# A change to a kernel

A Trainium2 kernel in Tile for eight cores. Each change is traced through the code before it is run; then its result is given, and at the end why.

## The inputs

From the reference program:

~~~python
kernel_name = 'mk_macaron_d1_jaxref_r8_c379bd'
~~~

The reference program's inputs, by name, type and shape, before any split over the cores:

~~~text
L0_attn_x: bfloat16 [8, 256, 128]
L0_attn_qkv_w: bfloat16 [384, 128]
L0_attn_proj_w: bfloat16 [128, 128]
L0_attn_proj_b: bfloat16 [128]
L0_attn_slopes: bfloat16 [16]
L0_ffn_router_w: bfloat16 [128, 8]
L0_ffn_w1: bfloat16 [8, 128, 352]
L0_ffn_v1: bfloat16 [8, 128, 352]
L0_ffn_w2: bfloat16 [8, 352, 128]
L0_ffn_bias: bfloat16 [128]
~~~

## The kernel

This version passes the check below.

~~~python
import numpy as np
import ml_dtypes
import concourse.bass as bass
import concourse.tile as tile
from concourse import mybir
from concourse.masks import make_identity
from concourse.libnrt import PhysicalAddress, logical_to_physical_core_id
from concourse.kernels.custom_comms.operand import get_peer_info
F32 = mybir.dt.float32
F16 = mybir.dt.float16
BF = mybir.dt.bfloat16
U32 = mybir.dt.uint32
I32 = mybir.dt.int32
ACT = mybir.ActivationFunctionType
ALU = mybir.AluOpType
AX = mybir.AxisListType
NCORE = 8
N = 256
C = 128
H = 16
HD = 8
E = 8
F = 352
THR = 160.0
NCH = E * F // 128
ORDER_1 = """
U0 U1 E0 U2 U3 w512 t0 U4 E2 U5 E4 U6 c0 E1 gP4 gD2 E3 gD0 V0 V5 gD1 E5 V4 fD0 gP3 U7
E6 V1 pD5 C4 U8 V8 gP6 E7 fD1 Y0 U9 E8 fD4 U10 E9 V9 qD5 gP7 V10 pD8 E10 Y5 V3 C10 gD9 Y1
qP8 fD3 V7 C9 Y4 V2 C7 pD10 Y3 fD9 h0 C2 V6 qP10 fD7 Y8 C6 Y9 fD2 Y7 Y2 fD6 Y10 Y6 """
ORDER_2 = """
U0 U1 E0 V0 U2 E1 V1 pD0 t0 E2 U3 pD1 V3 E3 U4 V4 c0 E4 V2 pD3 gP2 U5 C4 V5 qD1 U6
E5 qD3 U7 qP0 fD2 Y1 E6 U8 E7 Y3 pD5 U9 gP4 E8 V9 gD6 Y0 E9 gD7 Y2 gD8 U10 C9 qP5 V8 fD4
E10 V6 gD9 V7 fD8 C6 Y4 gP10 V10 C7 fD9 Y5 Y8 fD6 C10 Y9 fD7 Y6 fD10 Y7 Y10 """
def input_shard_spec():
    return {"L0_attn_x": (("core_a", "core_b", "hbm"), None, None)}
def _consts():
    ident = np.eye(128, dtype=np.float32)
    sel = np.zeros((128, 128), np.float32)
    selr = np.zeros((128, 128), np.float32)
    for r in range(128):
        j, d = (r % 32) // HD, r % HD
        sel[r, 32 * j + d] = 1.0
        if d >= 4:
            selr[r, 32 * j + d - 4] = -1.0
        else:
            selr[r, 32 * j + d + 4] = 1.0
    a_ = np.arange(128)[:, None]
    b_ = np.arange(128)[None, :]
    d_qk = np.minimum(b_ - a_, 0).astype(np.float32)
    d_kq = np.minimum(a_ - b_, 0).astype(np.float32)
    hsel = np.zeros((128, H), np.float32)
    hsel[np.arange(128), np.arange(128) // HD] = 1.0
    pos = np.arange(N)
    late = (pos >= 128).astype(np.float32)
    early = 1.0 - late
    arow = np.zeros((4, 32, 2, N), np.float32)
    arow[:, 0, 0] = late
    arow[:, 1, 1] = pos * early
    arow[:, 2, 0] = -pos * late
    arow[:, 3, 1] = early
    arow[:, 4, 1] = -1.0
    smask = np.zeros((4, 32, 4, 32), np.float32)
    aone = np.zeros((4, 32, 4, 32), np.float32)
    smask[:, 0, :, 8] = 8.0
    aone[:, 1, :, 8] = 1.0
    aone[:, 2, :, 9] = 1.0
    smask[:, 3, :, 9] = 8.0
    aone[:, 4, :, 10] = 1.0
    cb = np.concatenate([ident, sel, selr, d_qk, d_kq, hsel, arow.reshape(128, 512), smask.reshape(128, 128),
                         aone.reshape(128, 128)], axis=1).astype(ml_dtypes.bfloat16)
    inv = 1.0 / 10000.0 ** (np.arange(0, HD, 2, dtype=np.float32) / HD)
    fr = np.arange(N, dtype=np.float32)[:, None] * inv[None, :]
    cos = np.cos(fr).T
    sin = np.sin(fr).T
    rows = np.arange(128) % 4
    sc = HD ** -0.5
    trig = np.stack([cos[rows] * sc, cos[rows], sin[rows] * sc, sin[rows]], axis=1)
    trig = np.ascontiguousarray(trig.reshape(128, 4 * N)).astype(np.float32)
    return cb, trig
def kernel(tc, ins, outs):
    nc = tc.nc
    out = outs[0]
    x_in = ins["L0_attn_x"]
    cb_np, trig_np = _consts()
    cb_d = nc.inline_tensor(cb_np, name="cb_tab")
    trig_d = nc.inline_tensor(np.ascontiguousarray(trig_np[:, 0:2 * N]), name="trig_tab")
    trs_d = nc.inline_tensor(trig_np[:, 2 * N:].astype(np.float16), name="trs_tab")
    with tc.sbuf_pool(name="w", bufs=1) as wp, tc.tile_pool(name="dr", bufs=1, space=bass.MemoryType.DRAM) as dp, tc.sbuf_pool(name="s", bufs=2) as sp, \
         tc.psum_pool(name="pm", bufs=1) as pm, \
         tc.manual_schedule():
        xb = wp.tile([128, 2, C], BF, name="xb")
        nc.sync.dma_start(out=xb[:], in_=x_in[0].rearrange("(i p) d -> p i d", p=128))
        w1 = wp.tile([128, E * F], BF, name="w1")
        v1 = wp.tile([128, E * F], BF, name="v1")
        w2 = wp.tile([128, NCH, C], BF, name="w2")
        rw = wp.tile([128, E], BF, name="rw")
        nc.scalar.dma_start(out=rw[:], in_=ins["L0_ffn_router_w"][:, :])
        nc.sync.dma_start(out=w1[:].rearrange("d (e f) -> d e f", e=E), in_=ins["L0_ffn_w1"].rearrange("e d f -> d e f"))
        nc.sync.dma_start(out=v1[:].rearrange("d (e f) -> d e f", e=E), in_=ins["L0_ffn_v1"].rearrange("e d f -> d e f"))
        nc.sync.dma_start(out=w2[:], in_=ins["L0_ffn_w2"].rearrange("e f d -> (e f) d").rearrange("(p c) d -> p c d", c=NCH))
        bias = wp.tile([128, 2, C], BF, name="bias")
        nc.sync.dma_start(out=bias[:, 0, :], in_=ins["L0_ffn_bias"][None, :].broadcast_to([128, C]))
        nc.sync.dma_start(out=bias[:, 1, :], in_=ins["L0_attn_proj_b"][None, :].broadcast_to([128, C]))
        slc = wp.tile([H, 1], BF, name="slc")
        nc.sync.dma_start(out=slc[:], in_=ins["L0_attn_slopes"][:, None], allow_slow_non_contiguous=True)
        qw = wp.tile([128, 3, C], BF, name="qw")
        nc.sync.dma_start(out=qw[:], in_=ins["L0_attn_qkv_w"].rearrange("(t p) c -> p t c", p=128))
        pw = wp.tile([128, C], BF, name="pw")
        nc.sync.dma_start(out=pw[:], in_=ins["L0_attn_proj_w"][:, :])
        cb = wp.tile([128, cb_np.shape[1]], BF, name="cb")
        nc.sync.dma_start(out=cb[:], in_=cb_d[:, :])
        trig = wp.tile([128, 2 * N], F32, name="trig")
        nc.sync.dma_start(out=trig[:], in_=trig_d[:, :])
        trs = wp.tile([128, 2 * N], F16, name="trs")
        nc.sync.dma_start(out=trs[:], in_=trs_d[:, :])
        idb = wp.tile([128, 128], BF, name="idb")
        make_identity(nc, idb[:])
        c16 = wp.tile([128, 128], F16, name="c16")
        make_identity(nc, c16[:])
        id16 = c16[:]
        iot = wp.tile([128, 2, E], F32, name="iot")
        nc.gpsimd.iota(iot[:], pattern=[[0, 2], [1, E]], base=0, channel_multiplier=0, allow_small_or_imprecise_dtypes=True)
        slp = wp.tile([128, H], BF, name="slp")
        nc.scalar.dma_start(out=slp[:], in_=ins["L0_attn_slopes"][None, :].broadcast_to([128, H]))
        ident = cb[:, 0:128]
        sel = cb[:, 128:256]
        selr = cb[:, 256:384]
        d_qk = cb[:, 384:512]
        d_kq = cb[:, 512:640]
        hsel = cb[:, 640:656]
        arow = cb[:, 656:1168]
        smask = cb[:, 1168:1296]
        aone = cb[:, 1296:1424]
        nc.scalar.preload_act_table_set("natural_log_exp_and_others")
        junk = wp.tile([128, 512], BF, name="junk")
        nc.vector.memset(junk[:], 0.0)
        ones = wp.tile([128, 1], BF, name="ones")
        nc.vector.memset(ones[:], 1.0)
        epsc = wp.tile([128, 1], F32, name="epsc")
        nc.vector.memset(epsc[:], 1e-5)
        def warm(k, n=512, pool=pm, tag="m"):
            if not k:
                return
            wt = pool.tile([128, 512], F32, tag=tag, name="warm")
            for _ in range(k):
                nc.tensor.matmul(out=wt[:, 0:n], lhsT=junk[:, 0:128], rhs=junk[:, 0:n], start=True, stop=True)
        hb = wp.tile([128, 1, C], F32, name="hb")
        xpre1 = wp.tile([128, 2, C], F32, name="xpre1")
        sl8 = wp.tile([128, H], F32, name="sl8")
        sI = wp.tile([128, H, 128], BF, name="sI")
        alhs = wp.tile([128, 4, 32], BF, name="alhs")
        neg = wp.tile([H, 1], BF, name="neg")
        wT = wp.tile([128, 3, 128], BF, name="wT")
        wP = wp.tile([128, 4, 128], BF, name="wP")
        pwp = wp.tile([128, H, 32], BF, name="pwp")
        M = wp.tile([128, 2, 128], BF, name="M")
        V = wp.tile([128, 2, H, 32], BF, name="V")
        ones32 = wp.tile([128, 32], BF, name="ones32")
        mean = wp.tile([128, 128], BF, name="mean")
        idf = wp.tile([128, 128], F32, name="idf")
        rwc = wp.tile([128, E], F32, name="rwc")
        rws = wp.tile([128, 2, E], BF, name="rws")
        nc.vector.memset(mean[:], 0.5 / C)
        nc.vector.memset(V[:], 0.0)
        nc.vector.memset(pwp[:], 0.0)
        nc.vector.memset(M[:], 0.0)
        nc.vector.memset(ones32[:], 1.0)
        make_identity(nc, idf[:])
        def scaled_ident(a, b):
            nc.gpsimd.tensor_tensor(out=sI[:, a:b, :], in0=id16.rearrange("p (o k) -> p o k", o=1).broadcast_to([128, b - a, 128]),
                                    in1=sl8[:, a:b].rearrange("p (h o) -> p h o", o=1).broadcast_to([128, b - a, 128]), op=ALU.mult)
        def pool_0():
            nc.gpsimd.tensor_scalar(out=sl8[:], in0=slp[:], scalar1=8.0, scalar2=None, op0=ALU.mult)
            scaled_ident(0, 4)
        def pool_2():
            nc.gpsimd.tensor_scalar(out=hb[:], in0=bias[:, 0:1, :], scalar1=0.5, scalar2=None, op0=ALU.mult)
            nc.gpsimd.tensor_tensor(out=xpre1[:], in0=xb[:], in1=hb[:].broadcast_to([128, 2, C]), op=ALU.add)
        def pool_3():
            for g in range(4):
                r = slice(32 * g, 32 * g + 32)
                nc.gpsimd.tensor_tensor(out=alhs[r], in0=smask[r].rearrange("p (h r) -> p h r", r=32),
                                        in1=slp[r, 4 * g:4 * g + 4].rearrange("p (h o) -> p h o", o=1).broadcast_to([32, 4, 32]), op=ALU.mult)
            nc.gpsimd.tensor_tensor(out=alhs[:], in0=alhs[:], in1=aone.rearrange("p (h r) -> p h r", r=32), op=ALU.add)
            nc.gpsimd.tensor_scalar(out=neg[:], in0=slc[:], scalar1=0.0, scalar2=None, op0=ALU.is_lt)
            scaled_ident(4, H)
        def centred_router(rm):
            nc.vector.scalar_tensor_tensor(out=rwc[:], in0=rw[:], scalar=0.5, in1=rm[:], op0=ALU.mult, op1=ALU.subtract)
            nc.vector.tensor_copy(out=rws[:, 0, :], in_=rwc[:])
            nc.vector.tensor_tensor(out=rws[:, 1, :], in0=rwc[:], in1=rws[:, 0, :], op=ALU.subtract)
        def layernorm_T(xt, dst, after_rstd, nwarm, pe_work=None):
            st = sp.tile([128, 2, 6], F32, tag="st", name="st")
            mv = sp.tile([128, 2, 2], F32, tag="mv", name="mv")
            rstd = sp.tile([128, 2], F32, tag="rstd", name="rstd")
            xn = sp.tile([128, 2, C], F16, tag="xn", name="xn")
            for i in range(2):
                nc.vector.bn_stats(out=st[:, i, :], in_=xt[:, i, :])
            for i in range(2):
                nc.vector.bn_aggr(out=mv[:, i, :], in_=st[:, i, :])
            lnv = sp.tile([128, 2], F32, tag="lnv", name="lnv")
            nc.scalar.activation(out=lnv[:], in_=mv[:, :, 1], func=ACT.Ln, bias=epsc[:])
            nc.scalar.activation(out=rstd[:], in_=lnv[:], func=ACT.Exp, scale=-0.5)
            after_rstd()
            if nwarm:
                warm(nwarm)
            if pe_work:
                pe_work()
            ps = pm.tile([128, 2, 128], F16, tag="m", name="lnT")
            for i in range(2):
                nc.vector.tensor_scalar(out=xn[:, i, :], in0=xt[:, i, :], scalar1=mv[:, i, 0:1], scalar2=rstd[:, i:i + 1],
                                        op0=ALU.subtract, op1=ALU.mult)
                nc.tensor.transpose(out=ps[:, i, :], in_=xn[:, i, :], identity=id16)
            warm(1, 512, tag="y")
            nc.vector.tensor_copy(out=dst[:].rearrange("p (i t) -> p i t", i=2), in_=ps[:])
        vec, pool = nc.vector, nc.gpsimd
        def small(name, dt=F32, shape=(128, 2, E)):
            return sp.tile(list(shape), dt, tag=name, name=name)
        def norm(xs, xr, xdt, lg, router=None, rows=None, copy_rows=None, warms=(0, 0, 0)):
            r = {n: small(n) for n in ("mx", "z", "mk", "mk2", "th", "den", "rden", "ez", "num")}
            st, mv, rstd, lnv = small("st", shape=(128, 2, 6)), small("mv", shape=(128, 2, 2)), small("rstd", shape=(128, 2)), small("lnv", shape=(128, 2))
            xn, ix = small("xn", F16, (128, 2, C)), small("ix", U32)
            xnT = r["xnT"] = sp.tile([128, N], F16, tag="xnT", name="xnT")
            for i in range(2):
                vec.bn_stats(out=st[:, i, :], in_=xs[i])
            for i in range(2):
                vec.bn_aggr(out=mv[:, i, :], in_=st[:, i, :])
            if router:
                router()
            xrT = small("xrT" + str(xdt), xdt, (128, 2, 128))
            if xdt == F32:
                nc.scalar.copy(out=xrT[:], in_=xr)
            else:
                vec.tensor_copy(out=xrT[:], in_=xr)
            nc.scalar.activation(out=lnv[:], in_=mv[:, :, 1], func=ACT.Ln, bias=epsc[:])
            nc.scalar.activation(out=rstd[:], in_=lnv[:], func=ACT.Exp, scale=-0.5)
            nc.scalar.preload_act_table_set("gelu_and_others")
            parts = [rwc[:]] if xdt == F32 else [rws[:, 0, :], rws[:, 1, :]]
            warm(warms[0], 256)
            for i in range(2):
                for k, part in enumerate(parts):
                    nc.tensor.matmul(out=lg[:, i, :], lhsT=xrT[:, i, :], rhs=part, start=(i == 0 and k == 0), stop=(i == 1 and k == len(parts) - 1),
                                     skip_group_check=True)
            if copy_rows:
                warm(1)
                warm(1, 384)
                copy_rows()
            lnT = pm.tile([128, 2, 128], F16, tag="m", name="lnT")
            for i in range(2):
                vec.tensor_scalar(out=xn[:, i, :], in0=(rows or xs)[i], scalar1=mv[:, i, 0:1], scalar2=rstd[:, i:i + 1],
                                  op0=ALU.subtract, op1=ALU.mult)
                nc.tensor.transpose(out=lnT[:, i, :], in_=xn[:, i, :], identity=id16)
            warm(warms[1], warms[2], *warms[3:])
            mx, z, mk, mk2 = r["mx"], r["z"], r["mk"], r["mk2"]
            for i in range(2):
                vec.max(out=mx[:, i, :], in_=lg[:, i, :])
            for i in range(2):
                vec.max_index(out=ix[:, i, :], in_max=mx[:, i, :], in_values=lg[:, i, :])
            vec.tensor_tensor(out=z[:], in0=lg[:], in1=mx[:, :, 0:1].broadcast_to([128, 2, E]), op=ALU.subtract)
            vec.tensor_copy(out=xnT[:].rearrange("p (i t) -> p i t", i=2), in_=lnT[:])
            r["rstd"] = rstd
            vec.tensor_tensor(out=mk[:], in0=iot[:], in1=ix[:, :, 0:1].broadcast_to([128, 2, E]), op=ALU.is_equal)
            vec.tensor_tensor(out=mk2[:], in0=iot[:], in1=ix[:, :, 1:2].broadcast_to([128, 2, E]), op=ALU.is_equal)
            vec.tensor_tensor(out=mk[:], in0=mk[:], in1=mk2[:], op=ALU.add)
            return r
        def ffn(r, xpre, dst, pf, order, hooks):
            nb = NCH // 2
            up, vp, gs, vb, mid, hs = ([None] * nb for _ in range(6))
            xnT = r["xnT"]
            G = sp.tile([128, N], BF, tag="G", name="G")
            Gb = G[:].rearrange("p (o t) -> p o t", o=1).broadcast_to([128, 2, N])
            gx = small("gx", F16, (128, 2, E, 16))
            sm, rs = small("sm", shape=(128, 2)), small("rs", shape=(128, 2))
            th, den, rden, ez, num, mk = (r[n] for n in ("th", "den", "rden", "ez", "num", "mk"))
            y, Gp = [None, None], []
            def up_proj(w, b):
                t = pf.tile([128, 2, N], F32, tag="f", name="u")
                for k in range(2):
                    nc.tensor.matmul(out=t[:, k, :], lhsT=w[:, 2 * b + k::NCH], rhs=xnT[:], start=(k == 0), stop=True, skip_group_check=True)
                return t
            def half(name):
                return sp.tile([128, 2, N], BF, tag=name, name=name, bufs=nb)
            def times(eng, name, a, b):
                t = half(name)
                eng.tensor_tensor(out=t[:], in0=a, in1=b, op=ALU.mult)
                return t
            def v(b):
                return vp[b][:] if vb[b] is None else vb[b][:]
            for i in range(2):
                nc.scalar.activation(out=th[:, i, :], in_=r["z"][:, i, :], func=ACT.Tanh, scale=r["rstd"][:, i:i + 1])
            vec.tensor_scalar(out=den[:], in0=th[:], scalar1=-1.0, scalar2=1.0, op0=ALU.mult, op1=ALU.add)
            vec.scalar_tensor_tensor(out=num[:], in0=th[:], scalar=1.0, in1=mk[:], op0=ALU.add, op1=ALU.mult)
            vec.reciprocal(out=rden[:], in_=den[:])
            vec.tensor_tensor(out=gx[:], in0=num[:].rearrange("p i (e o) -> p i e o", o=1).broadcast_to([128, 2, E, 16]),
                              in1=rden[:].rearrange("p i (e o) -> p i e o", o=1).broadcast_to([128, 2, E, 16]), op=ALU.mult)
            vec.scalar_tensor_tensor(out=ez[:], in0=th[:], scalar=1.0, in1=rden[:], op0=ALU.add, op1=ALU.mult)
            ys = [o for o in order if o[0] == "Y"]
            ds = [o for o in order if o[1] == "D"]
            for o in order:
                kind, b = o[0], int(o[2:] if o[1] in "DP" else o[1:])
                eng = pool if o[1] == "P" else vec
                if kind == "U":
                    up[b] = up_proj(w1, b)
                elif kind == "V":
                    vp[b] = up_proj(v1, b)
                elif kind == "E":
                    gs[b] = half("g")
                    nc.scalar.activation(out=gs[b][:], in_=up[b][:], func=ACT.Gelu)
                elif kind == "C":
                    vb[b] = half("vb")
                    nc.scalar.copy(out=vb[b][:], in_=vp[b][:])
                elif kind == "t":
                    Gp.append(pm.tile([128, 2, 128], F16, tag="m", name="Gp"))
                    for i in range(2):
                        nc.tensor.transpose(out=Gp[0][:, i, :], in_=gx[:, i, :, :].rearrange("p e o -> p (e o)"), identity=id16)
                elif kind == "c":
                    vec.tensor_copy(out=G[:].rearrange("p (i t) -> p i t", i=2), in_=Gp[0][:])
                    vec.tensor_reduce(out=sm[:], in_=ez[:], axis=AX.X, op=ALU.add)
                elif kind == "g":
                    mid[b] = times(eng, "mid", gs[b][:], Gb)
                elif kind == "f":
                    hs[b] = times(eng, "h", v(b), mid[b][:])
                elif kind == "p":
                    mid[b] = times(eng, "mid", v(b), gs[b][:])
                elif kind == "q":
                    hs[b] = times(eng, "h", mid[b][:], Gb)
                elif kind == "h":
                    hooks["mid"]()
                elif kind == "w":
                    warm(1, b, tag="y")
                elif kind == "Y":
                    first, last = o == ys[0], o == ys[-1]
                    if first:
                        y[0] = pm.tile([128, C], F32, tag="y", name="y0")
                        y[1] = pm.tile([128, C], F32, tag="m", name="y1")
                    for k, i in [(k, i) for i in range(2) for k in range(2)] if last else [(k, i) for k in range(2) for i in range(2)]:
                        nc.tensor.matmul(out=y[i][:], lhsT=hs[b][:, k, i * 128:(i + 1) * 128], rhs=w2[:, 2 * b + k, :],
                                         start=(first and k == 0), stop=(last and k == 1))
                if o == ds[-5]:
                    vec.reciprocal(out=rs[:], in_=sm[:])
                if o == ds[-4]:
                    vec.tensor_scalar(out=rs[:], in0=rs[:], scalar1=0.5, scalar2=None, op0=ALU.mult)
            if "end" in hooks:
                hooks["end"]()
            for i in range(2):
                vec.scalar_tensor_tensor(out=dst[i], in0=y[i][:], scalar=rs[:, i:i + 1], in1=xpre[:, i, :],
                                         op0=ALU.mult, op1=ALU.add)
        def prepare(x, bv, name):
            xpre = sp.tile([128, 2, C], F32, tag="xpre", name=name)
            pool.tensor_tensor(out=xpre[:], in0=x, in1=bv.broadcast_to([128, 2, C]), op=ALU.add)
            return xpre
        def attention(xt, nwarm, tail):
            xnT = sp.tile([128, N], F16, tag="xnT", name="xnT")
            with tc.psum_pool(name="pa", bufs=6, reuse_waits="tile") as pa:
                wt_ps = pa.tile([128, 3, 128], BF, tag="a", name="wt_ps")
                wp_ps = pm.tile([128, 4, 128], BF, tag="y", name="wp_ps")
                for t in range(3):
                    nc.tensor.transpose(out=wt_ps[:, t, :], in_=qw[:, t, :], identity=ident)
                for g in range(4):
                    nc.tensor.transpose(out=wp_ps[:, g, :], in_=pwp[:, 4 * g:4 * g + 4, :].rearrange("p h r -> p (h r)"), identity=ident)
                gq0 = [pa.tile([128, 256], F32, tag="a", name="gq0")[:] for _ in range(2)]
                gqv = [None] + [pa.tile([128, 512], F32, tag="a", name="gq")[:] for _ in range(3)]
                gqq = [gq0[0]] + [t[:, 0:256] for t in gqv[1:]]
                gqk = [gq0[1]] + [t[:, 256:512] for t in gqv[1:]]
                def onto_gq(lhsT, rhs, **kw):
                    for g in range(4):
                        if g:
                            nc.tensor.matmul(out=gqv[g], lhsT=lhsT(g), rhs=rhs(g), skip_group_check=True, **kw)
                        else:
                            nc.tensor.matmul(out=gqq[0], lhsT=lhsT(0), rhs=rhs(0)[:, 0:256], skip_group_check=True, **kw)
                    nc.tensor.matmul(out=gqk[0], lhsT=lhsT(0), rhs=rhs(0)[:, 256:512], skip_group_check=True, **kw)
                rows = [slice(32 * g, 32 * g + 32) for g in range(4)]
                def alibi_rows():
                    onto_gq(lambda g: alhs[rows[g]].rearrange("p h r -> p (h r)"), lambda g: arow[rows[g]], start=True, stop=False)
                def weight_evac():
                    nc.scalar.copy(out=wT[:], in_=wt_ps[:])
                    nc.scalar.copy(out=wP[:], in_=wp_ps[:])
                layernorm_T(xt, xnT, weight_evac, nwarm, alibi_rows)
                qkp = pa.tile([128, 2, N], F32, tag="a", name="qkp")
                xpre = prepare(xt[:], bias[:, 1:2, :], "xpre")
                xparts = sp.tile([128, 2, 2, C], BF, tag="xparts", name="xparts")
                pool.tensor_copy(out=xparts[:, 0], in_=xpre[:])
                pool.tensor_tensor(out=xparts[:, 1], in0=xpre[:], in1=xparts[:, 0], op=ALU.subtract)
                qk2 = pm.tile([128, 2, N], F32, tag="y", name="qk2")
                for dst_ps in (qkp, qk2):
                    for t in range(2):
                        nc.tensor.matmul(out=dst_ps[:, t, :], lhsT=wT[:, t, :], rhs=xnT[:], start=(t == 0), stop=True, skip_group_check=True)
                A = sp.tile([128, 512], BF, tag="A", name="A")
                B = sp.tile([128, 512], BF, tag="B", name="B")
                sq = sp.tile([128, 512], BF, tag="sq", name="sq")
                qkf = qkp[:].rearrange("p a b -> p (a b)")
                qkb = sp.tile([128, 512], BF, tag="qkb", name="qkb")
                nc.scalar.copy(out=qkb[:], in_=qk2[:].rearrange("p a b -> p (a b)"))
                nc.scalar.activation(out=sq[:], in_=qk2[:].rearrange("p a b -> p (a b)"), func=ACT.Square)
                warm(2)
                nc.vector.tensor_tensor(out=A[:], in0=qkf, in1=trig[:, 0:512], op=ALU.mult)
                ss = pm.tile([128, 4, H], F32, tag="m", name="ss")
                onto_gq(lambda g: sel[rows[g]], lambda g: A[rows[g]], start=False, stop=False)
                nc.vector.tensor_tensor(out=B[:], in0=qkb[:], in1=trs[:], op=ALU.mult)
                for t in range(4):
                    nc.tensor.matmul(out=ss[:, t, :], lhsT=sq[:, t * 128:(t + 1) * 128], rhs=hsel, start=(t == 0), stop=True, skip_group_check=True)
                onto_gq(lambda g: selr[rows[g]], lambda g: B[rows[g]], start=False, stop=True)
                vp = pm.tile([128, 2, C], F32, tag="y", name="vp")
                for i in range(2):
                    nc.tensor.matmul(out=vp[:, i, :], lhsT=xnT[:, i * 128:(i + 1) * 128], rhs=wT[:, 2, :], start=(i == 0), stop=True,
                                     skip_group_check=True)
                qs = [sp.tile([128, 256], BF, tag=f"q{g}", name=f"q{g}", bufs=1)[:] for g in (0, 2)]
                ks = [sp.tile([128, 256], BF, tag=f"k{g}", name=f"k{g}", bufs=1)[:] for g in (0, 2)]
                both = [sp.tile([128, 512], BF, tag=f"qk{g}", name=f"qk{g}", bufs=1)[:] for g in (1, 3)]
                qs = [qs[0], both[0][:, 0:256], qs[1], both[1][:, 0:256]]
                ks = [ks[0], both[0][:, 256:512], ks[1], both[1][:, 256:512]]
                nc.scalar.copy(out=qs[0], in_=gqq[0])
                nm = sp.tile([128, 1], F32, tag="nm", name="nm")
                nc.vector.tensor_reduce(out=nm[:], in_=ss[:].rearrange("p t h -> p (t h)"), axis=AX.X, op=ALU.max)
                bad = sp.tile([128, 1], BF, tag="bad", name="bad")
                nc.vector.tensor_scalar(out=bad[:], in0=nm[:], scalar1=THR, scalar2=None, op0=ALU.is_gt)
                nc.vector.tensor_copy(out=ks[0], in_=gqk[0])
                cnt = pm.tile([1, 1], F32, tag="m", name="cnt")
                nc.tensor.matmul(out=cnt[:], lhsT=neg[:], rhs=ones[0:H, :], start=True, stop=False)
                nc.tensor.matmul(out=cnt[:], lhsT=bad[:], rhs=ones[:], start=False, stop=True)
                flag = sp.tile([1, 1], I32, tag="flag", name="flag")
                nc.vector.tensor_copy(out=flag[:], in_=cnt[:])
                nc.vector.tensor_copy(out=ks[2], in_=gqv[2][:, 256:512])
                nc.scalar.copy(out=both[0], in_=gqv[1])
                nc.scalar.copy(out=qs[2], in_=gqv[2][:, 0:256])
                nc.scalar.copy(out=V[:, :, :, 0:HD], in_=vp[:].rearrange("p i (h d) -> p i h d", d=HD))
                nc.scalar.copy(out=both[1], in_=gqv[3])
            with tc.psum_pool(name="pu", bufs=3, reuse_waits="tile") as pu:
                def unit(T, g, jj):
                    unit_dots(T, g, jj)
                    unit_diag(T, g, jj)
                def unit_dots(T, g, jj):
                    for i in range(2):
                        for j in (2 * jj, 2 * jj + 1):
                            nc.tensor.matmul(out=T[:, j % 2, i, :], lhsT=ks[g][32 * j:32 * j + 32, i * 128:(i + 1) * 128],
                                             rhs=qs[g][32 * j:32 * j + 32, :], start=(i == 0), stop=False, skip_group_check=True)
                def unit_diag(T, g, jj):
                    for j in (2 * jj, 2 * jj + 1):
                        for i in range(2):
                            nc.tensor.matmul(out=T[:, j % 2, i, i * 128:(i + 1) * 128], lhsT=sI[:, 4 * g + j, :], rhs=d_kq,
                                             start=False, stop=True, skip_group_check=True)
                def max_pass(S):
                    Mv = M[:].rearrange("p i (j r) -> p j i r", r=32)
                    for g in range(4):
                        for jj in range(2):
                            for i in range(2):
                                for j in (2 * jj, 2 * jj + 1):
                                    nc.tensor.matmul(out=S[:, j % 2, i, :], lhsT=qs[g][32 * j:32 * j + 32, i * 128:(i + 1) * 128],
                                                     rhs=ks[g][32 * j:32 * j + 32, :], start=(i == 0), stop=False, skip_group_check=True)
                            for j in (2 * jj, 2 * jj + 1):
                                for i in range(2):
                                    nc.tensor.matmul(out=S[:, j % 2, i, i * 128:(i + 1) * 128], lhsT=sI[:, 4 * g + j, :], rhs=d_qk,
                                                     start=False, stop=True, skip_group_check=True)
                            nc.vector.tensor_reduce(out=Mv[:, 2 * jj:2 * jj + 2, :, 10], in_=S[:], axis=AX.X, op=ALU.max)
                        Mt = pm.tile([128, 2, 128], BF, tag="m", name="Mt")
                        for i in range(2):
                            nc.tensor.transpose(out=Mt[:, i, :], in_=M[:, i, :], identity=ident)
                        nc.vector.tensor_tensor(out=qs[g], in0=Mt[:].rearrange("p i t -> p (i t)"), in1=qs[g], op=ALU.add)
                    unit(S, 0, 0)
                T00 = pu.tile([128, 2, 2, N], F32, tag="u", name="T")
                unit(T00, 0, 0)
                warm(1, tag="m")
                rv = nc.values_load(flag[0:1, 0:1], engines=(mybir.EngineType.PE, mybir.EngineType.DVE), min_val=0, max_val=144,
                                    skip_runtime_bounds_check_because="the flag is only compared with zero")
                with tc.If(rv > 0):
                    max_pass(T00)
                Ps = [[None, None] for _ in range(4)]
                Ts = [[None, None] for _ in range(4)]
                OD = [None] * 4
                Dn = [None] * 4
                On = [None] * 4
                def scores(g):
                    for jj in range(2):
                        if (g, jj) == (0, 0):
                            Ts[g][jj] = T00
                            continue
                        Ts[g][jj] = pu.tile([128, 2, 2, N], F32, tag="u", name="T")
                        unit_dots(Ts[g][jj], g, jj)
                    for jj in range(2):
                        if (g, jj) != (0, 0):
                            unit_diag(Ts[g][jj], g, jj)
                        P = Ps[g][jj] = sp.tile([128, 2, 2, N], BF, tag="P", name="P", bufs=5)
                        nc.scalar.activation(out=P[:], in_=Ts[g][jj][:], func=ACT.Exp)
                def pv(g):
                    last = g == 3
                    OD[g] = pm.tile([128, 2, N], F32, tag=("m", "y")[g % 2], name="OD")
                    Dn[g] = pu.tile([128, N], F32, tag="u", name="Dn")[:] if last else OD[g][:, 1, :]
                    def part(kind, heads):
                        for kt in range(2):
                            for j in heads:
                                o = OD[g][32 * j:32 * j + 32, 0, :] if kind == 0 else Dn[g][32 * j:32 * j + 32, :]
                                lhsT = V[:, kt, 4 * g + j, :] if kind == 0 else ones32[:]
                                nc.tensor.matmul(out=o, lhsT=lhsT, rhs=Ps[g][j // 2][:, j % 2, kt, :],
                                                 start=(kt == 0 and (kind == 0 or last)), stop=(kt == 1), skip_group_check=True)
                    if last:
                        part(1, (0, 1))
                        part(0, (0, 1))
                        for i in range(2):
                            for k in range(2):
                                nc.tensor.matmul(out=rowsum[i], lhsT=ident, rhs=xparts[:, k, i, :], start=(i == 0 and k == 0), stop=False,
                                                 skip_group_check=True)
                        part(1, (2, 3))
                        part(0, (2, 3))
                    else:
                        part(0, range(4))
                        part(1, range(4))
                def normalize(g):
                    rec = sp.tile([128, N], F32, tag="rec", name="rec")
                    if g < 2:
                        nc.vector.reciprocal(out=rec[:], in_=Dn[g])
                    else:
                        ln = sp.tile([128, N], F32, tag="lnd", name="lnd")
                        nc.scalar.activation(out=ln[:], in_=Dn[g], func=ACT.Ln)
                        nc.scalar.activation(out=rec[:], in_=ln[:], func=ACT.Exp, scale=-1.0)
                    On[g] = sp.tile([128, N], BF, tag="On", name="On", bufs=4)
                    nc.vector.tensor_tensor(out=On[g][:], in0=OD[g][:, 0, :], in1=rec[:], op=ALU.mult)
                scores(0)
                scores(1)
                for g in range(4):
                    if g == 3:
                        sums = pu.tile([128, 2, 512], F32, tag="u", name="sums")
                        rowsum = [sums[:, 0, i * C:(i + 1) * C] for i in range(2)]
                    pv(g)
                    normalize(g)
                    if g + 2 < 4:
                        scores(g + 2)
                xr = sums[:, 1, 0:N].rearrange("p (i t) -> p i t", i=2)
                for i in range(2):
                    for k in range(2):
                        nc.tensor.matmul(out=xr[:, i, :], lhsT=xparts[:, k, i, :], rhs=ident, start=(i == 0 and k == 0), stop=False, skip_group_check=True)
                for g in range(4):
                    for i in range(2):
                        nc.tensor.matmul(out=rowsum[i], lhsT=On[g][:, i * 128:(i + 1) * 128], rhs=wP[:, g, :], start=False, stop=(g == 3),
                                         skip_group_check=True)
                    nc.tensor.matmul(out=sums[:, 1, 0:N], lhsT=wP[:, g, :], rhs=On[g][:], start=False, stop=(g == 3),
                                     skip_group_check=True)
                return tail(rowsum, xr, pu)
        x1 = wp.tile([128, 2, C], F32, name="x1")
        x2 = wp.tile([128, 2, C], F32, name="x2")
        mine = [wp.tile([128, C], BF, name=f"mine{i}") for i in range(2)]
        every = [dp.tile([NCORE - 1, 128, C], BF, name=f"every{i}", addr_space="Local") for i in range(2)]
        for i in range(2):
            nc.sync.dma_start(out=every[i][:].rearrange("r p d -> p r d"),
                              in_=junk[:, 0:C].rearrange("p (o d) -> p o d", o=1).broadcast_to([128, NCORE - 1, C]))
        with tc.psum_pool(name="pf", bufs=6, reuse_waits="tile") as pf:
            xr = pf.tile([128, 2, 128], BF, tag="f", name="xr")
            rm = pf.tile([128, E], F32, tag="f", name="rm")
            lg = pf.tile([128, 2, E], F32, tag="f", name="lg")
            warm(4)
            for i in range(2):
                nc.tensor.transpose(out=xr[:, i, :], in_=xb[:, i, :], identity=idb[:])
            nc.tensor.matmul(out=rm[:], lhsT=mean[:], rhs=rw[:], start=True, stop=True)
            warm(2)
            r = norm([xb[:, i, :] for i in range(2)], xr[:], BF, lg, router=lambda: centred_router(rm), warms=(1, 1, 512, pf, "f"))
            pool_0()
            def end():
                pool_3()
                nc.scalar.copy(out=pwp[:, :, 0:HD], in_=pw[:].rearrange("p (h d) -> p h d", d=HD))
                nc.scalar.preload_act_table_set("natural_log_exp_and_others")
            ffn(r, xpre1, [x1[:, i, :] for i in range(2)], pf, ORDER_1.split(), {"mid": pool_2, "end": end})
        def to_ffn(rowsum, xr, pu):
            lg = pm.tile([128, 2, E], F32, tag="y", name="lg")
            warm(1)
            def copy_rows():
                for i in range(2):
                    vec.tensor_copy(out=x2[:, i, :], in_=rowsum[i])
            return norm(rowsum, xr, F32, lg, rows=[x2[:, i, :] for i in range(2)], copy_rows=copy_rows, warms=(1, 2, 448, pu, "u"))
        r = attention(x1, 4, to_ffn)
        xpre = prepare(x2[:], hb[:], "xpre")
        with tc.psum_pool(name="pf", bufs=6, reuse_waits="tile") as pf:
            ffn(r, xpre, [m[:] for m in mine], pf, ORDER_2.split(), {})
        with tc.collective(replica_groups=[list(range(NCORE))], shared_outs=[e[:] for e in every], sems=2) as cc:
            for arm in tc.SwitchCoreId([mybir.EngineType.Pool, mybir.EngineType.SP], n=256):
                first = arm.logical - arm.logical % NCORE
                def place(r):
                    return PhysicalAddress.from_phys(logical_to_physical_core_id(first + r, arm.node_id_4), node_id=arm.node_id_4)
                rank = arm.logical % NCORE
                to = [None] + [get_peer_info(place(r), place(0)) for r in range(1, NCORE)]
                if rank:
                    for i in range(2):
                        cc.remote_dma(every[i][rank - 1], mine[i][:], remote_sem=cc.sems[i], pid=to[rank].peer_pid,
                                      routing_id=to[rank].peer_routing_id, dma_engine_mask=to[rank].peer_dma_mask)
                else:
                    cc.wait_entry_barrier(synchronizes=[e[:] for e in every])
                    for i in range(2):
                        cc.wait_inc(cc.sems[i], sum(bin(t.peer_dma_mask).count("1") for t in to[1:]), acquire=[every[i][:]])
                    for i in range(2):
                        nc.sync.dma_start(out=out[0, i * 128:(i + 1) * 128], in_=mine[i][:])
                    for i in range(2):
                        nc.sync.dma_start(out=out[1:NCORE, i * 128:(i + 1) * 128], in_=every[i][:])
~~~

## The check

Each version is built for the chip and then run in the instruction-level simulator with its race detector on. The run must end, and the outputs must be finite and agree with the reference within bounds. A version can fail by a data race, a semaphore race, a deadlock, NaN or inf, wrong values, a read of memory that it has not written, or a refusal by the build. The simulator fills memory that was never written with NaN and refuses most reads of bytes that still belong to an earlier tile. Tile gives a tile its slot at its first write; tiles of one tag take their slots in the order in which the code first writes them, while other ready work may be reordered; a deadlock over slots is found when the kernel is built. The race detector takes semaphore waits and drains, with what follows from them, as order. Queue order serves between TensorE's matmuls and transposes, except in the row-tile case below; on another engine it does not order a compute instruction's write after an earlier compute instruction's read, whatever the distance. It also counts as data races, when nothing orders them, two engines on one PSUM bank and 32-partition quadrant, reads included; two matmuls from different row tiles of one tiling mode into one bank and quadrant; and two Pool instructions in which different Q7 cores both read or both write the same 16 partitions, the cores being counted from each operand's start partition. A wait on an engine's compute instruction covers its earlier compute instructions. Most reads of SBUF or PSUM bytes last written under another tensor's name are refused, padding included.

## Change 1, to the kernel above

~~~diff
--- before.py
+++ after.py
@@ -395,34 +395,27 @@
                 ss = pm.tile([128, 4, H], F32, tag="m", name="ss")
                 onto_gq(lambda g: sel[rows[g]], lambda g: A[rows[g]], start=False, stop=False)
                 nc.vector.tensor_tensor(out=B[:], in0=qkb[:], in1=trs[:], op=ALU.mult)
+                onto_gq(lambda g: selr[rows[g]], lambda g: B[rows[g]], start=False, stop=True)
                 for t in range(4):
                     nc.tensor.matmul(out=ss[:, t, :], lhsT=sq[:, t * 128:(t + 1) * 128], rhs=hsel, start=(t == 0), stop=True, skip_group_check=True)
-                onto_gq(lambda g: selr[rows[g]], lambda g: B[rows[g]], start=False, stop=True)
                 vp = pm.tile([128, 2, C], F32, tag="y", name="vp")
                 for i in range(2):
                     nc.tensor.matmul(out=vp[:, i, :], lhsT=xnT[:, i * 128:(i + 1) * 128], rhs=wT[:, 2, :], start=(i == 0), stop=True,
                                      skip_group_check=True)
-                qs = [sp.tile([128, 256], BF, tag=f"q{g}", name=f"q{g}", bufs=1)[:] for g in (0, 2)]
-                ks = [sp.tile([128, 256], BF, tag=f"k{g}", name=f"k{g}", bufs=1)[:] for g in (0, 2)]
-                both = [sp.tile([128, 512], BF, tag=f"qk{g}", name=f"qk{g}", bufs=1)[:] for g in (1, 3)]
-                qs = [qs[0], both[0][:, 0:256], qs[1], both[1][:, 0:256]]
-                ks = [ks[0], both[0][:, 256:512], ks[1], both[1][:, 256:512]]
+                q0, k0 = (sp.tile([128, 256], BF, tag=n, name=n, bufs=1)[:] for n in ("q0", "k0"))
+                both = [sp.tile([128, 512], BF, tag=f"qk{g}", name=f"qk{g}", bufs=1)[:] for g in range(1, 4)]
+                qs = [q0] + [t[:, 0:256] for t in both]
+                ks = [k0] + [t[:, 256:512] for t in both]
                 nc.scalar.copy(out=qs[0], in_=gqq[0])
+                nc.vector.tensor_copy(out=ks[0], in_=gqk[0])
                 nm = sp.tile([128, 1], F32, tag="nm", name="nm")
                 nc.vector.tensor_reduce(out=nm[:], in_=ss[:].rearrange("p t h -> p (t h)"), axis=AX.X, op=ALU.max)
                 bad = sp.tile([128, 1], BF, tag="bad", name="bad")
                 nc.vector.tensor_scalar(out=bad[:], in0=nm[:], scalar1=THR, scalar2=None, op0=ALU.is_gt)
-                nc.vector.tensor_copy(out=ks[0], in_=gqk[0])
-                cnt = pm.tile([1, 1], F32, tag="m", name="cnt")
-                nc.tensor.matmul(out=cnt[:], lhsT=neg[:], rhs=ones[0:H, :], start=True, stop=False)
-                nc.tensor.matmul(out=cnt[:], lhsT=bad[:], rhs=ones[:], start=False, stop=True)
+                nc.vector.tensor_copy(out=both[2], in_=gqv[3])
+                nc.scalar.copy(out=both[0], in_=gqv[1])
+                nc.scalar.copy(out=both[1], in_=gqv[2])
                 flag = sp.tile([1, 1], I32, tag="flag", name="flag")
-                nc.vector.tensor_copy(out=flag[:], in_=cnt[:])
-                nc.vector.tensor_copy(out=ks[2], in_=gqv[2][:, 256:512])
-                nc.scalar.copy(out=both[0], in_=gqv[1])
-                nc.scalar.copy(out=qs[2], in_=gqv[2][:, 0:256])
-                nc.scalar.copy(out=V[:, :, :, 0:HD], in_=vp[:].rearrange("p i (h d) -> p i h d", d=HD))
-                nc.scalar.copy(out=both[1], in_=gqv[3])
             with tc.psum_pool(name="pu", bufs=3, reuse_waits="tile") as pu:
                 def unit(T, g, jj):
                     unit_dots(T, g, jj)
@@ -454,31 +447,41 @@
                         for i in range(2):
                             nc.tensor.transpose(out=Mt[:, i, :], in_=M[:, i, :], identity=ident)
                         nc.vector.tensor_tensor(out=qs[g], in0=Mt[:].rearrange("p i t -> p (i t)"), in1=qs[g], op=ALU.add)
-                    unit(S, 0, 0)
-                T00 = pu.tile([128, 2, 2, N], F32, tag="u", name="T")
-                unit(T00, 0, 0)
-                warm(1, tag="m")
-                rv = nc.values_load(flag[0:1, 0:1], engines=(mybir.EngineType.PE, mybir.EngineType.DVE), min_val=0, max_val=144,
-                                    skip_runtime_bounds_check_because="the flag is only compared with zero")
-                with tc.If(rv > 0):
-                    max_pass(T00)
                 Ps = [[None, None] for _ in range(4)]
                 Ts = [[None, None] for _ in range(4)]
                 OD = [None] * 4
                 Dn = [None] * 4
                 On = [None] * 4
-                def scores(g):
-                    for jj in range(2):
-                        if (g, jj) == (0, 0):
-                            Ts[g][jj] = T00
-                            continue
+                def exps(g, jj, P):
+                    nc.scalar.activation(out=P[:], in_=Ts[g][jj][:], func=ACT.Exp)
+                def scores(g, todo=(0, 1)):
+                    for jj in todo:
                         Ts[g][jj] = pu.tile([128, 2, 2, N], F32, tag="u", name="T")
                         unit_dots(Ts[g][jj], g, jj)
-                    for jj in range(2):
-                        if (g, jj) != (0, 0):
-                            unit_diag(Ts[g][jj], g, jj)
-                        P = Ps[g][jj] = sp.tile([128, 2, 2, N], BF, tag="P", name="P", bufs=5)
-                        nc.scalar.activation(out=P[:], in_=Ts[g][jj][:], func=ACT.Exp)
+                    for jj in todo:
+                        unit_diag(Ts[g][jj], g, jj)
+                        Ps[g][jj] = sp.tile([128, 2, 2, N], BF, tag="P", name="P", bufs=5)
+                        if (g, jj) != (1, 0):
+                            exps(g, jj, Ps[g][jj])
+                def begin():
+                    scores(0, (0,))
+                    cnt = pm.tile([1, 1], F32, tag="m", name="cnt")
+                    nc.tensor.matmul(out=cnt[:], lhsT=neg[:], rhs=ones[0:H, :], start=True, stop=False)
+                    nc.tensor.matmul(out=cnt[:], lhsT=bad[:], rhs=ones[:], start=False, stop=True)
+                    nc.vector.tensor_copy(out=flag[:], in_=cnt[:])
+                    nc.vector.tensor_copy(out=V[:, :, :, 0:HD], in_=vp[:].rearrange("p i (h d) -> p i h d", d=HD))
+                    scores(0, (1,))
+                    scores(1, (0,))
+                    rv = nc.values_load(flag[0:1, 0:1], engines=(mybir.EngineType.PE, mybir.EngineType.DVE, mybir.EngineType.Activation),
+                                        min_val=0, max_val=144, skip_runtime_bounds_check_because="the flag is only compared with zero")
+                    with tc.If(rv > 0):
+                        max_pass(Ts[0][0])
+                        for g, jj in ((0, 0), (0, 1), (1, 0)):
+                            unit(Ts[g][jj], g, jj)
+                        for jj in range(2):
+                            exps(0, jj, Ps[0][jj])
+                    exps(1, 0, Ps[1][0])
+                    scores(1, (1,))
                 def pv(g):
                     last = g == 3
                     OD[g] = pm.tile([128, 2, N], F32, tag=("m", "y")[g % 2], name="OD")
@@ -512,8 +515,7 @@
                         nc.scalar.activation(out=rec[:], in_=ln[:], func=ACT.Exp, scale=-1.0)
                     On[g] = sp.tile([128, N], BF, tag="On", name="On", bufs=4)
                     nc.vector.tensor_tensor(out=On[g][:], in0=OD[g][:, 0, :], in1=rec[:], op=ALU.mult)
-                scores(0)
-                scores(1)
+                begin()
                 for g in range(4):
                     if g == 3:
                         sums = pu.tile([128, 2, 512], F32, tag="u", name="sums")
~~~

### Trace

1. The hunks, in order.
   - Hunk 1: `onto_gq(selr, B)` moves ahead of the `ss` matmuls (pa banks, pm tag `m`).
   - Hunk 1: q/k tiles are regrouped as `q0`, `k0` and `qk1`..`qk3`. `gqv[2]` is now evacuated whole on ScalarE and `gqv[3]` on VectorE.
   - Hunk 1: `cnt`, the flag copy and the `V` copy leave this block.
   - Hunk 2: the `T00` preamble and `warm(1, tag="m")` go. `scores` gains `todo`, and `exps` and `begin` are new. The `If` now follows three score tiles and two exps, with Activation among its engines.
   - Hunk 3: `begin()` replaces `scores(0)` and `scores(1)`.

2. Moved `onto_gq`. The alibi rows open each bank with `start=True`, `sel` follows, and `selr` ends with `stop=True`. For g=1..3, bank `gqv[g]` is written only from partitions 32g..32g+31, so row tile g alone touches it; the two g=0 halves lie in two separate tiles. Moving `ss` later keeps the order inside each bank. `ss` is in tag `m`, whose last user was `warm(2)`, also on TensorE. It needs only `sq`, which ScalarE makes after `qkb`. `vp` takes tag `y` once `qkb` and `sq` have read `qk2`. Nothing depends on the swapped order.

3. Regrouped tiles. `qs` is `[q0, both[0], both[1], both[2]]` by 0:256, and `ks` likewise by 256:512. Both are indexed by g = 0..3, and `gqv[1..3]` fill `both[0..2]` with 512 columns each, so every byte is written under the tile that is read. The SBUF tag `qk2` belongs to pool `sp`, while the PSUM tile named `qk2` has tag `y` in `pm`; the tag sets are separate. The size does not grow: two 256-column tiles became one 512-column tile. Each PSUM bank now has one evacuating engine: `gqq[0]`, `gqv[1]`, `gqv[2]` on ScalarE and `gqk[0]`, `gqv[3]` on VectorE. All are fp32 reads into bf16 SBUF, legal for both.

4. Are banks and slots enough? `pm` holds tags `m` and `y`, one bank each. `pu` tiles are 2·2·256·4 = 4096 bytes, two banks, times three, which makes 8 in all. Over `pa`, `qkp` takes the slot of `wt_ps`. The T tiles therefore cover `qkp`/`gqq[0]`, then `gqk[0]`/`gqv[1]`, then `gqv[2]`/`gqv[3]`, if slots are laid out in order. In any layout every reader of these is issued before `begin()`, so each release has a producer ahead of it.

5. Could the queues wait in a circle?
   - TensorE: T(0,0), `cnt`, T(0,1), T(1,0), flag load.
   - ScalarE: `qs[0]`, `both[0]`, `both[1]`, exp(0,0), exp(0,1), flag load.
   - VectorE: `ks[0]`, `nm`, `bad`, `both[2]`, flag copy, `V` copy, flag load.

   T(0,0) needs `qs[0]`, `ks[0]`; `cnt` needs `bad`; T(1,0) needs `both[0]` and the evacuated banks. The exps need only finished T tiles. Each arrow points to earlier work, so there is no cycle up to the branch.

6. Slots after the branch. The tag `u` order is T00, T01, T10, then T11, which needs the slot of T00. The accessors of T00 end inside the `If`, and T11 is first written in `scores(1, (1,))`, after it. T20 then waits for exp(0,1) and T21 for exp(1,0), both issued earlier. For tag `P` with `bufs=5`: P00, P01, P10, P11, P20 take slots 0..4, and P21 needs P00 released by `pv(0)`, which runs before `scores(2)`. P10 is created before the branch but first written by `exps(1, 0, ...)`, still ahead of P11. No slot waits on later work.

7. Is P10 read unwritten, or T10 read stale? `scores` skips the exp only for (1,0), and `begin` issues it unconditionally after the `If`. For g=2,3 the condition is true and both exps run. Every P that `pv` reads has a writer.

8. The taken branch. `max_pass(Ts[0][0])` adds the negating row of maxima to all four `qs[g]`. Tiles computed before it were (0,0), (0,1), (1,0), and exactly these are rebuilt by `unit`. P00 and P01 are recomputed inside, P10 after, and T11 onward use the new `qs`. T10 has no reader before the branch, so rewriting it loses nothing. In `unit_dots`, i=0 with `start=True` clears the bits of the bank at j%2; i=1 then overwrites because its bits are clear, and the diagonals add. The Trainium skill's PSUM page describes that clear as covering the whole bank on the quadrants written, which fits one head per bank.

9. Row tiles into one bank. In T(0,0), j=0 goes to bank 0 and j=1 to bank 1; in T(0,1), j=2 and j=3 do. During `max_pass` the same S takes row tiles 0,1 and then 2,3, but a VectorE reduce of S lies between, and Tile must make the next writes wait for it. The rebuilds use the same row tiles as the first build of each tile. Across reused `pa` banks, an evacuation on another engine lies between the two TensorE writes.

10. Are the new ScalarE accesses ordered? Inside the branch exp(0,0) reads T00 after TensorE rewrites it, and TensorE's rewrite of T01 must follow the earlier exp(0,1) read. Tile tracks both through the tile accesses, and Activation is among the `values_load` engines, so ScalarE holds the register the branch tests. The second write of P00 precedes any `pv` read. The `exp` table stays in the set preloaded for natural log and exp.

11. `cnt`, `V` and tag `m`. `ss` is read by `nm` on VectorE before `cnt` takes the bank; `cnt` is read by the flag copy; then `Mt` or `OD[0]` follows. `vp` is read by the `V` copy on VectorE before `OD[1]` takes tag `y` in `pv(1)`. `V` was zeroed earlier and its first 8 columns per head are filled before `pv(0)`. Dropping the warm matmul removes only junk writes.

12. Could an early exp overflow? Without the flag, `ss` is at most 160 per head for q and k, so the dot product scaled by 8^-0.5 is at most about 57, and exp is finite in fp32 and bf16. Non-negative slopes only lower it. With the flag set, an inf could appear in P00 or P01. Whether these inputs set the flag is not printed; a guard threshold suggests the rare path.

13. Weighing. The riskiest new access is the conditional ScalarE rewrite of P00 and P01 from rebuilt T00 and T01. It is closed by `engines=(... mybir.EngineType.Activation)` with Tile's tracking, and by `exps(1, 0, Ps[1][0])` after the branch. The remaining doubts are the transient inf on the guarded path and the builder's handling of a third engine in the branch. No printed line leads to a failure, so the forecast is a pass.

Verdict before the run: it passes the check (chance of passing: 80 in 100).

### Result

The version passed the check.

## Why change 1 passed

A near version deadlocked:

~~~text
concourse.bass_interp.DeadlockException: Deadlock detected!
Core 0, ins I-584, BassTilePoolBoundary (release boundary of pool pa) from kernel.py::352 deadlocked waiting for instruction I-604, InstTensorCopy from kernel.py::474 to complete in instruction I-584
Core 0, ins I-584, BassTilePoolBoundary (release boundary of pool pa) from kernel.py::352 deadlocked waiting for instruction I-2003, BassTileRelease from test.py::541 to start in instruction I-584
Core 0, ins I-585, BassTilePoolBoundary (alloc boundary of pool pu) from kernel.py::420 deadlocked waiting for instruction I-584, BassTilePoolBoundary (release boundary of pool pa) from kernel.py::352 to start in instruction I-585
[cut]
~~~

From that version to this one (the hunks that bear on the fault; one other is left out):

~~~diff
--- before.py
+++ after.py
@@ -414,7 +413,7 @@
                 bad = sp.tile([128, 1], BF, tag="bad", name="bad")
                 nc.vector.tensor_scalar(out=bad[:], in0=nm[:], scalar1=THR, scalar2=None, op0=ALU.is_gt)
-                nc.vector.tensor_copy(out=ks[2], in_=gqv[2][:, 256:512])
+                nc.vector.tensor_copy(out=both[2], in_=gqv[3])
                 nc.scalar.copy(out=both[0], in_=gqv[1])
-                nc.scalar.copy(out=qs[2], in_=gqv[2][:, 0:256])
+                nc.scalar.copy(out=both[1], in_=gqv[2])
                 flag = sp.tile([1, 1], I32, tag="flag", name="flag")
             with tc.psum_pool(name="pu", bufs=3, reuse_waits="tile") as pu:
@@ -471,6 +470,5 @@
                     nc.tensor.matmul(out=cnt[:], lhsT=bad[:], rhs=ones[:], start=False, stop=True)
                     nc.vector.tensor_copy(out=flag[:], in_=cnt[:])
-                    nc.scalar.copy(out=V[:, :, :, 0:HD], in_=vp[:].rearrange("p i (h d) -> p i h d", d=HD))
-                    nc.vector.tensor_copy(out=both[1], in_=gqv[3])
+                    nc.vector.tensor_copy(out=V[:, :, :, 0:HD], in_=vp[:].rearrange("p i (h d) -> p i h d", d=HD))
                     scores(0, (1,))
                     scores(1, (0,))
~~~

The change could most easily have broken where pool `pa` closes and pool `pu` opens over its banks. `begin()` writes its first score tile right away, so no reader of a `pa` tile may wait behind that write. The line that keeps this right is `nc.vector.tensor_copy(out=both[2], in_=gqv[3])`, which stands inside the `pa` block. With `qs[0]`, `ks[0]`, `both[0]` and `both[1]` beside it, all five evacuated accumulators are read before `pu` is entered.

The near version copied `gqv[3]` inside `begin()`, by `nc.vector.tensor_copy(out=both[1], in_=gqv[3])`, after the first scores. Its message says that I-584, the release boundary of pool `pa`, waits for I-604, an InstTensorCopy, and that I-585, the alloc boundary of `pu`, waits for I-584. I-604 is that copy: the message places it at line 474, and the hunk that starts at line 471 prints the copy as its fourth line. On VectorE it comes behind the flag copy, which needs `cnt`, and under `tc.manual_schedule()` the `cnt` matmuls stand behind T(0,0), which needs `pu`, so the boundary waits for an instruction behind itself. The rule, from the message, is that `pu`'s boundary waits for `pa`'s, which waits for the readers of its tiles. `vp` is a `pm` tile, so copying it late is harmless here.

On a chip. No chip run of this version is shown, and a pass in the simulator leaves that open.

The trace in hindsight. The forecast was right. Step 4 decided it: it states that every reader of the `pa` banks is issued before `begin()`, and step 3 lists the five copies among them. Step 5 supports it with queue orders that hold no cycle.

Step 4's layout is wrong in one point: it places `gqk[0]` by the order of the tile() calls, but a slot is given at the first write, and `onto_gq` writes `gqk[0]` last. Laid out in that order, the T tiles cover `qkp`/`gqq[0]`, then `gqv[1]`/`gqv[2]`, then `gqv[3]`/`gqk[0]`; the conclusion, drawn for any layout, stands. Step 12 left open whether the inputs set the flag, a guess it marked; the pass does not show which way the branch went. The pass settles that a branch with Activation among its engines builds and gets through the simulator; whether its body ran is not shown.

To carry over. When evacuation of a PSUM pool's tiles is moved around the opening of a pool that reuses its banks, check that no read of the old pool's tiles waits behind the first write to the new pool.
